# A change to a kernel

A Trainium2 kernel in raw Bass. Each change is traced through the code before it is run; then its result is given, and at the end why.

## The inputs

From the reference program:

~~~python
kernel_name = 'mk_pixart_seq_d4_seqx_r8_6cc8f3'
~~~

The reference program's inputs, by name, type and shape:

~~~text
x: float32 [32, 100, 128]
cond_1024: float32 [32, 128]
ctx_1024: float32 [32, 1444, 128]
L0_xcond_W_mod: float32 [128, 768]
L0_xcond_b_mod: float32 [768]
L0_xcond_W_qkv: float32 [128, 384]
L0_xcond_b_qkv: float32 [384]
L0_xcond_W_proj: float32 [128, 128]
L0_xcond_b_proj: float32 [128]
L0_xcond_W_qc: float32 [128, 128]
L0_xcond_b_qc: float32 [128]
L0_xcond_W_kvc: float32 [128, 256]
L0_xcond_b_kvc: float32 [256]
L0_xcond_W_cproj: float32 [128, 128]
L0_xcond_b_cproj: float32 [128]
L0_xcond_W_mlp1: float32 [128, 512]
L0_xcond_b_mlp1: float32 [512]
L0_xcond_W_mlp2: float32 [512, 128]
L0_xcond_b_mlp2: float32 [128]
L1_xcond_ln1_g: float32 [128]
L1_xcond_ln1_b: float32 [128]
L1_xcond_aff1_w: float32 [128, 256]
L1_xcond_aff1_b: float32 [256]
L1_xcond_ln2_g: float32 [128]
L1_xcond_ln2_b: float32 [128]
L1_xcond_aff2_w: float32 [128, 256]
L1_xcond_aff2_b: float32 [256]
L1_xcond_sa_qw: float32 [128, 128]
L1_xcond_sa_qb: float32 [128]
L1_xcond_sa_kw: float32 [128, 128]
L1_xcond_sa_kb: float32 [128]
L1_xcond_sa_vw: float32 [128, 128]
L1_xcond_sa_vb: float32 [128]
L1_xcond_sa_ow: float32 [128, 128]
L1_xcond_sa_ob: float32 [128]
L1_xcond_ca_qw: float32 [128, 128]
L1_xcond_ca_qb: float32 [128]
L1_xcond_ca_kw: float32 [128, 128]
L1_xcond_ca_kb: float32 [128]
L1_xcond_ca_vw: float32 [128, 128]
L1_xcond_ca_vb: float32 [128]
L1_xcond_ca_ow: float32 [128, 128]
L1_xcond_ca_ob: float32 [128]
L1_xcond_ffn_w1: float32 [128, 512]
L1_xcond_ffn_b1: float32 [512]
L1_xcond_ffn_w2: float32 [512, 128]
L1_xcond_ffn_b2: float32 [128]
L2_xcond_ln_gamma: float32 [128]
L2_xcond_ln_beta: float32 [128]
L2_xcond_Wq: float32 [128, 128]
L2_xcond_Wk: float32 [128, 128]
L2_xcond_Wv: float32 [128, 128]
L2_xcond_router_W: float32 [384, 3]
L2_xcond_router_b: float32 [3]
L2_xcond_e_w1: float32 [3, 384, 256]
L2_xcond_e_b1: float32 [3, 256]
L2_xcond_e_w2: float32 [3, 256, 128]
L2_xcond_e_b2: float32 [3, 128]
L2_xcond_gate_w1: float32 [384, 128]
L2_xcond_gate_b1: float32 [128]
L2_xcond_gate_w2: float32 [128, 128]
L2_xcond_gate_b2: float32 [128]
L2_xcond_out_w: float32 [128, 128]
L2_xcond_out_b: float32 [128]
L3_xcond_adaln_w: float32 [128, 768]
L3_xcond_adaln_b: float32 [768]
L3_xcond_qkv_w: float32 [128, 384]
L3_xcond_qkv_b: float32 [384]
L3_xcond_sa_proj_w: float32 [128, 128]
L3_xcond_sa_proj_b: float32 [128]
L3_xcond_q_w: float32 [128, 128]
L3_xcond_q_b: float32 [128]
L3_xcond_kv_w: float32 [128, 256]
L3_xcond_kv_b: float32 [256]
L3_xcond_ca_proj_w: float32 [128, 128]
L3_xcond_ca_proj_b: float32 [128]
L3_xcond_fc1_w: float32 [128, 512]
L3_xcond_fc1_b: float32 [512]
L3_xcond_fc2_w: float32 [512, 128]
L3_xcond_fc2_b: float32 [128]
~~~

## The kernel

This version passes the check below. Parts that the changes do not touch are left out, as marked.

~~~python
import concourse.bass as bass
from concourse import mybir
from contextlib import ExitStack
F32 = mybir.dt.float32
BF16 = mybir.dt.bfloat16
ACT = mybir.ActivationFunctionType
ALU = mybir.AluOpType
AX = mybir.AxisListType
P = 128
B = 32
N = 100
S = 1444
T = B * N
HEADS = 16
HD = P // HEADS
CH = 4 * N
# ... lines 17 to 19 left out
PAIRS = HEADS // 2
# ... lines 21 to 26 left out
VW = HD + 1
SCALE = float(HD) ** -0.5
UNROLL = 4
LAG = 3
# ... lines 31 to 34 left out
CROWS = HD * len(SLOT_K)
# ... lines 36 to 39 left out
def wait(eng, sem, value):
    if isinstance(value, int) and value <= 0:
        return
    eng.wait_ge(sem, value)
class Batch:
    def __init__(self, i, off, lag):
        self.i, self.off, self.lag = i, off, lag
        self.b, self.s, self.r = i * lag + off, off % lag, i + off // lag
    def prev(self):
        return Batch(self.i, self.off - 1, self.lag)
def tok(buf, c, n=CH):
    return buf[:, bass.ds(c * n, n)]
def bank(g, c):
    return g.ps[:, bass.ds(c * BANK, CH)]
# ... lines 54 to 65 left out
        for k, (w, src) in enumerate(zip(weights, sources)):
            ins = g.nc.tensor.matmul(bank(g, c), w, src(c), start=(k == 0), stop=(k == len(weights) - 1))
        ins.then_inc(full, 1)
def dve_center(g, dve, src, xc, mean_full, centered):
    for c in chunks(dve):
        dve.wait_ge(mean_full, c + 1)
        g.nc.vector.tensor_tensor(tok(xc, c), tok(src, c), bank(g, c), ALU.subtract).then_inc(centered, 1)
# ... lines 73 to 88 left out
def pool_normalize(g, pool, xc, sq, rstd_ready, normed):
    for c in chunks(pool):
        pool.wait_ge(rstd_ready, c + 1)
        g.nc.gpsimd.tensor_tensor(tok(xc, c), tok(xc, c), tok(sq, c), ALU.mult).then_inc(normed, 1)
def dve_modulate(g, dve, xn, mul, add, normed, modulated):
    for c in chunks(dve):
        dve.wait_ge(normed, c + 1)
        for b in batches_of(c):
            g.nc.vector.tensor_scalar(tok(xn, b, N), tok(xn, b, N), mul[:, bass.ds(b, 1)], add[:, bass.ds(b, 1)],
                                      ALU.mult, ALU.add).then_inc(modulated, 1)
def act_split(g, act, f, parts, f_ready, high, rest, middle):
    for c in chunks(act):
        act.wait_ge(f_ready, c + 1)
        g.nc.scalar.activation(parts[:, 0, bass.ds(c * CH, CH)], tok(f, c), ACT.Copy).then_inc(high, 1)
    for c in chunks(act):
        act.wait_ge(rest, c + 1)
        g.nc.scalar.activation(parts[:, 1, bass.ds(c * CH, CH)], tok(f, c), ACT.Copy).then_inc(middle, 1)
def pool_split(g, pool, f, parts, high, rest, middle, low):
    for c in chunks(pool):
        pool.wait_ge(high, c + 1)
        g.nc.gpsimd.tensor_tensor(tok(f, c), tok(f, c), parts[:, 0, bass.ds(c * CH, CH)],
                                  ALU.subtract).then_inc(rest, 1)
    for c in chunks(pool):
        pool.wait_ge(middle, c + 1)
        g.nc.gpsimd.tensor_tensor(parts[:, 2, bass.ds(c * CH, CH)], tok(f, c),
                                  parts[:, 1, bass.ds(c * CH, CH)], ALU.subtract).then_inc(low, 1)
def sp_parts_out(g, sp, parts, dram, low, stored):
    for c in chunks(sp):
        sp.wait_ge(low, c + 1)
        sp.dma_start(dram[:, :, bass.ds(c * CH, CH)], parts[:, :, bass.ds(c * CH, CH)]).then_inc(stored, 16)
# ... lines 119 to 143 left out
def setup_phase(g, x, cond):
    nc = g.nc
    with ExitStack() as st:
# ... lines 147 to 152 left out
        with nc.Block() as block:
# ... lines 154 to 176 left out
            def _(dve):
# ... lines 178 to 180 left out
                nc.vector.tensor_scalar(g.csilu[:, :], g.csilu[:, :], 0.5, 0.5, ALU.mult, ALU.add).then_inc(ccopied, 1)
                dve.wait_ge(ccopied, 2)
                nc.vector.tensor_tensor(g.csilu[:, :], g.csilu[:, :], g.condT[:, :], ALU.mult).then_inc(ccopied, 1)
# ... lines 184 to 220 left out
def permute_phase(g, sb, weights, biases):
    nc = g.nc
    perm, wq, wk, b2 = sb("perm", [P, P]), sb("perm_wq", [P, P]), sb("perm_wk", [P, P]), sb("perm_b", [P, 2])
    out = lambda t: t[:, :].rearrange("p (e d j) -> p e d j", e=2, d=HD)
    src = lambda w: w.rearrange("p (e j d) -> p e d j", e=2, d=HD)
# ... lines 226 to 242 left out
def l1_mod_phase(g, pairs):
    nc = g.nc
    with ExitStack() as st:
        sem = Sems(g, st)
        done = sem("mod_folded")
        with nc.Block() as block:
            @block.vector
            def _(dve):
                n = 0
                for gamma, beta, ln_g, ln_b in pairs:
                    nc.vector.scalar_tensor_tensor(out=beta, in0=gamma, scalar=ln_b, in1=beta,
                                                   op0=ALU.mult, op1=ALU.add).then_inc(done, 1)
                    n += 1
                    dve.wait_ge(done, n)
                    nc.vector.tensor_scalar(gamma, gamma, ln_g, None, ALU.mult).then_inc(done, 1)
                    n += 1
def project_phase(g, src, xn, eps, mod, projections, residual=None, norm=True, attn=None):
    nc = g.nc
    with ExitStack() as st:
# ... lines 262 to 282 left out
        with nc.Block() as block:
# ... lines 284 to 296 left out
            def _(dve):
# ... lines 298 to 305 left out
                for i, (w, bias, dram, scale) in enumerate(projections):
                    for c in chunks(dve):
# ... lines 308 to 310 left out
                        nc.vector.tensor_scalar(tok(sq, c), bank(g, c), bias, scale, ALU.add,
                                                ALU.mult).then_inc(f_ready[i], 1)
# ... lines 313 to 342 left out
def pe_attention_close(g, pe, attn, A):
    pe_linear(g, pe, [attn["w"]], [lambda c: tok(g.oT, c)], A.o_ready, 1, None, A.full)
def dve_attention_close(g, dve, attn, A):
    nc = g.nc
    for c in chunks(dve):
        nc.vector.reciprocal(tok(g.den, c), tok(g.den, c)).then_inc(A.recip, 1)
# ... lines 349 to 353 left out
    else:
        for c in chunks(dve):
            dve.wait_ge(A.bank_read, c + 1)
            for b in batches_of(c):
                nc.vector.scalar_tensor_tensor(out=tok(g.xT, b, N), in0=tok(g.den, b, N),
                                               scalar=attn["gate"][:, bass.ds(b, 1)], in1=tok(g.xT, b, N),
                                               op0=ALU.mult, op1=ALU.add).then_inc(A.gated, 1)
def pool_attention_close(g, pool, A):
    for c in chunks(pool):
        pool.wait_ge(A.recip, c + 1)
        g.nc.gpsimd.tensor_tensor(tok(g.oT, c), tok(g.oT, c), tok(g.den, c), ALU.mult).then_inc(A.divided, 1)
def act_attention_close(g, act, attn, A):
    for c in chunks(act):
        act.wait_ge(A.divided, c + 1)
        g.nc.scalar.activation(tok(g.oT, c), tok(g.oT, c), ACT.Identity, bias=attn["vb"]).then_inc(A.o_ready, 1)
    if attn["gate"] is None:
        return
    for c in chunks(act):
        act.wait_ge(A.full, c + 1)
        g.nc.scalar.activation(tok(g.den, c), bank(g, c), ACT.Identity, bias=attn["b"]).then_inc(A.bank_read, 1)
def mlp_phase(g, attn, eps, mod, w1, b1, w2, b2, gelu, gate):
    nc = g.nc
    with ExitStack() as st:
# ... lines 377 to 380 left out
        hidden = [g.oT, g.den, sq, h2]
# ... lines 382 to 388 left out
        with nc.Block() as block:
# ... lines 390 to 401 left out
            def _(dve):
# ... lines 403 to 411 left out
                                                       in1=tok(g.xT, c), op0=ALU.add, op1=ALU.add).then_inc(x_done, 1)
                else:
                    for c in chunks(dve):
                        dve.wait_ge(y_read, c + 1)
                        for b in batches_of(c):
                            nc.vector.scalar_tensor_tensor(out=tok(g.xT, b, N), in0=tok(xn, b, N),
                                                           scalar=gate[:, bass.ds(b, 1)], in1=tok(g.xT, b, N),
                                                           op0=ALU.mult, op1=ALU.add).then_inc(x_done, 1)
            @block.gpsimd
            def _(pool):
                pool_attention_close(g, pool, A)
                pool_normalize(g, pool, xn, sq, rstd_ready, normed)
            @block.scalar
            def _(act):
                act_attention_close(g, act, attn, A)
                act_square(g, act, xn, sq, centered, squared)
                act_std(g, act, sq, var_read, std_ready)
                for m in range(4):
                    for c in chunks(act):
                        act.wait_ge(h_full[m], c + 1)
                        if m == 0:
                            act.wait_ge(modulated, B)
                        nc.scalar.activation(tok(hidden[m], c), bank(g, c), gelu,
                                             bias=b1[:, m:m + 1]).then_inc(h_ready[m], 1)
                if gate is not None:
                    for c in chunks(act):
                        act.wait_ge(y_full, c + 1)
                        nc.scalar.activation(tok(xn, c), bank(g, c), ACT.Identity, bias=b2).then_inc(y_read, 1)
def self_attention_phase(g, wv, xn):
    nc, ps = g.nc, g.ps
# ... lines 442 to 448 stand in the diff
    with ExitStack() as st:
        sem = Sems(g, st)
        sb = lambda name, shape, dt=F32: st.enter_context(nc.sbuf_tensor(f"{name}_{g.serial}", shape, dt))
        qextra = sb("qextra", [ROWS, PAIRS, 2 * CH], BF16)
        queries = [g.kst[1], g.kst[2], qextra]
        keys = g.kst[0]
        vals = [sb(f"vals{s}", [N, GB, HEADS, VW]) for s in range(LAG)]
        xb = [sb(f"xb{s}", [P, CH]) for s in range(LAG)]
# ... lines 457 to 463 stand in the diff
        v_full, v_read = sem("values_full"), sem("values_read")
        q_loaded, k_loaded, neg_loaded, o_moved = slots("q_loaded"), slots("k_loaded"), slots("negmax_loaded"), slots("o_moved")
        m_full, m_read, neg_steps = sem("max_full"), sem("max_read"), sem("negmax_steps")
        st_full, exp_done, pv_done, o_read = sem("scores_full"), sem("exp_done"), sem("pv_done"), sem("o_read")
        SET_UP = len(O_BANKS) + LAG
# ... lines 469 to 475 stand in the diff
            ins.then_inc(v_full, 1)
        def pe_max(k, t):
            b, s, r = k.b, k.s, k.r
# ... lines 479 to 485 stand in the diff
            for i in range(4):
                h = 4 * (t % 4) + i
                o = M_BANK + BANK * (t % 2) + N * i
                q0, k0 = CH * (h % 2) + N * bb, CH * s + N * bb
                ins = nc.tensor.matmul(ps[0:N, o:o + N], queries[s][0:SROWS, h // 2, q0:q0 + N],
# ... lines 491 to 497 stand in the diff
        def pe_scores(k, n):
            b, s, r = k.b, k.s, k.r
            bb, hf = n // 2, n % 2
            if n == 0:
                wait(g.pe, neg_loaded[s], 16 * MROWS * (r + 1))
            else:
                wait(g.pe, exp_done, H * b + n - 1)
            k0 = CH * s + N * bb
            for jj in range(4):
                o = ST_BANK + (2 * hf + jj // 2) * BANK + 2 * N * (jj % 2)
                both = queries[s][0:ROWS, 4 * hf + jj, 0:2 * CH].rearrange("p (e n) -> p e n", e=2)[:, :, N * bb:N * bb + N]
                ins = nc.tensor.matmul(ps[0:N, o:o + 2 * N].rearrange("p (e n) -> p e n", e=2),
                                       keys[0:ROWS, 4 * hf + jj, k0:k0 + N], both, start=True, stop=True)
            ins.then_inc(st_full, 1)
        def pe_values(k, n):
            b, s, r = k.b, k.s, k.r
            bb, hf = n // 2, n % 2
            if hf == 0:
                wait(g.pe, o_read, GB * b + bb - 1)
            if n == 0:
                wait(g.pe, v_read, b + 1)
            wait(g.pe, exp_done, H * b + n + 1)
            for i in range(8):
                h = 8 * hf + i
                q = 32 * (h % 4)
                o = O_BANKS[bb % 2] + N * (h // 4)
                ins = nc.tensor.matmul(ps[q:q + VW, o:o + N], vals[s][:, bb, h, :], probs[hf][0:N, N * i:N * i + N],
                                       start=(hf == 0 and i < 4), stop=True, skip_group_check=True)
            ins.then_inc(pv_done, 1)
        def pe_group(k3, k2=None):
            done = 0
            for n in range(H):
                pe_scores(k3, n)
                if k2 is not None:
                    for t in range(done, tiles_by(n)):
                        pe_max(k2, t)
                    done = tiles_by(n)
                if n:
                    pe_values(k3, n - 1)
                if k2 is not None and n == TURN_M:
                    pe_turn_max(k2)
                    pe_tokens_values(k2)
            pe_values(k3, H - 1)
        def act_values(k):
            wait(g.act, v_full, k.b + 1)
            nc.scalar.activation(vals[k.s][:, :, :, 0:HD],
# ... lines 544 to 549 stand in the diff
                wait(g.act, pv_done, H * k3.b + max(n - 1, 0))
                src = ps[0:N, (2 * hf) * BANK:(2 * hf + 2) * BANK].rearrange("p (k n) -> p k n", k=2)[:, :, 0:CH]
# ... lines 552 to 557 stand in the diff
            nc.vector.tensor_reduce(maxima[:, t // 4, c:c + 4], ps[0:N, at:at + CH].rearrange("p (h k) -> p h k", h=4),
# ... lines 559 to 579 stand in the diff
            if k3 is None:
                for t in range(MT):
                    dve_max(k2, t)
                dve_negmax(k2)
                return
            done = 0
            for n in range(H):
                if k2 is not None:
                    for t in range(done, tiles_by(n)):
                        dve_max(k2, t)
                    done = tiles_by(n)
                if n % 2 == 0 and n:
                    dve_out(k3, n // 2 - 1)
                if k2 is not None and n == TURN_M:
                    dve_negmax(k2)
            dve_out(k3, GB - 1)
        def pool_tokens(k):
            wait(g.pool, v_full, k.b - LAG + 1)
            nc.gpsimd.tensor_tensor(xb[k.s][:, :], tok(xn, k.b), g.zero[:, 0:1].to_broadcast([P, CH]), ALU.add).then_inc(tokens_ready, 1)
        def sp_stacks(k):
            b, s, r, sp = k.b, k.s, k.r, g.sp
            wait(sp, st_full, H * (b - LAG + 1))
            for slot, part in enumerate(Q_PARTS):
                for e in range(2):
                    src = g.qscr[:, part, bass.ds(b * CH, CH)].rearrange("(j q) n -> q j n", q=16)[8 * e:8 * e + 8]
                    at = 16 * slot + 8 * e
                    sp.dma_start(queries[s][at:at + 8, :, CH * e:CH * e + CH], src).then_inc(q_loaded[s], 16)
            for slot, part in enumerate(K_PARTS):
                src = g.kall[:, part, bass.ds(b * CH, CH)].rearrange("(j q) n -> q j n", q=16)
                sp.dma_start(keys[16 * slot:16 * slot + 16, :, CH * s:CH * s + CH], src).then_inc(k_loaded[s], 16)
        def sp_negmax(k):
            s, sp = k.s, g.sp
            wait(sp, neg_steps, 4 * k.b + 4)
            for e in range(2):
# ... lines 614 to 635 stand in the diff
        with nc.Block() as block:
            @block.tensor
            def _(pe):
                g.pe = pe
                pe.wait_ge(set_up, SET_UP)
                for t in range(MT):
                    pe_max(known(0), t)
                pe_turn_max(known(0))
                pe_tokens_values(known(0))
                pe_group(known(0), known(1))
                for i in range(loops):
                    for u in range(1, LAG + 1):
                        pe_group(at(i, u), at(i, u + 1))
                pe_group(known(G - 1))
            @block.scalar
            def _(act):
                g.act = act
                act.wait_ge(set_up, SET_UP)
                act_values(known(0))
                act_group(known(0), known(1))
                for i in range(loops):
# ... lines 657 to 662 stand in the diff
                nc.vector.memset(qextra[:, :, :], 0.0).then_inc(cleared, 1)
                for o in O_BANKS:
                    nc.vector.memset(ps[:, o:o + CH], 0.0).then_inc(set_up, 1)
                for s in range(LAG):
                    nc.vector.memset(vals[s][:, :, :, HD:VW], 1.0).then_inc(set_up, 1)
                dve_group(None, known(0))
                dve_group(known(0), known(1))
                for i in range(loops):
                    for u in range(1, LAG + 1):
                        dve_group(at(i, u), at(i, u + 1))
                dve_group(known(G - 1))
            @block.gpsimd
            def _(pool):
                g.pool = pool
                for b in range(LAG):
                    pool_tokens(known(b))
                for b in range(LAG, G):
                    pool_tokens(known(b))
            @block.sync
            def _(sp):
                g.sp = sp
                sp_stacks(known(0))
                sp_stacks(known(1))
                sp_negmax(known(0))
                sp.wait_ge(cleared, 1)
                for b in range(G):
                    if b == 1:
                        for i in range(loops - 1):
                            for u in range(1, LAG + 1):
                                sp_group(at(i, u), at(i, u + 1), at(i, u + 2))
# ... lines 693 to 699 stand in the diff
        self.b = i * lag + u
    def k(self, ahead):
        u = self.u + ahead
        if not self.looped and not 0 <= u < B:
            return None
        return Batch(self.i, u, self.lag)
def ring_tables(kt_tiles, skips):
    place, at = {}, 0
    order = []
    for kt, tiles in enumerate(kt_tiles):
        for tile in tiles:
            if tile in skips:
                at += 1
            place[tile] = at
            order.append(tile)
            at += 1
    assert at % 3 == 0
    older = {}
    for tile in order:
        same = [t for t in order if place[t] % 3 == place[tile] % 3]
        i = same.index(tile)
        older[tile] = [(t, 0) for t in reversed(same[:i])] + [(t, -1) for t in reversed(same)]
    return place, older
def cross_attention_phase(g, wk, kb, wv, normed):
    nc, ps = g.nc, g.ps
    kts = KTS
    KT = len(kts)
    H2 = 2 * KT
    widths, starts = [482, 482, 480], [0, 482, 964]
    MT = HEADS * 3
# ... lines 730 to 743 left out
    with ExitStack() as st:
        sem = Sems(g, st)
        sb = lambda name, shape, dt=F32: st.enter_context(nc.sbuf_tensor(f"{name}_{g.serial}", shape, dt))
        vals = [sb(f"vals{s}", [P, KT, HEADS, VW]) for s in range(LAG)]
        probs = [[sb(f"probs{i}{hf}", [P, 8 * N]) for hf in range(2)] for i in range(2)]
        spare = sb("spare", [1, 2])
        osb = [sb(f"osb{s}", [P, CH]) for s in range(LAG)]
        maxima = sb("maxima", [N, MT])
        rowmax = sb("rowmax", [N, HEADS])
        nparts = sb("nparts", [HEADS, 3, N], BF16)
# ... lines 754 to 761 left out
        slots = lambda name: [sem(f"{name}{s}") for s in range(LAG)]
        ctx_loaded, ctx_ready = slots("ctx_loaded"), sem("ctx_ready")
# ... lines 764 to 766 left out
        k_written, k_loaded = slots("k_written"), slots("k_loaded")
        qst_loaded, neg_loaded = slots("qstack_loaded"), slots("negmax_loaded")
        m_full, m_read, rowmax_ready, neg_steps = sem("max_full"), sem("max_read"), sem("rowmax_ready"), sem("negmax_steps")
        t_full = sem("turn_full")
        st_full, exp_done, pv_done = sem("scores_full"), sem("exp_done"), sem("pv_done")
        o_read, o_moved = sem("o_read"), slots("o_moved")
# ... lines 773 to 775 left out
        def slot_rows(s, e, first, n):
            return g.kscr[s].rearrange("(e r d) (j n) -> e (d j) r n", e=2, d=HD, j=PAIRS)[e, :, first:first + n]
        def max_tile(slot, x):
            return (slot.k(1), x + MAX_A) if x < MT - MAX_A else (slot.k(2), x - (MT - MAX_A))
        def prep_batch(slot, name):
            return slot.k(2) if name[0] == "V" else slot.k(3)
        def pe_ring_free(slot, tile):
            for t, back in older[tile]:
                if t == "turn":
                    k = slot.k(1 + back)
                    if k is not None:
                        wait(g.pe, neg_steps, 4 * (k.b + 1))
# ... lines 788 to 793 left out
                else:
                    k = slot.k((1 if t < MT - MAX_A else 2) + back)
                    if k is not None:
                        wait(g.pe, m_read, MT * k.b + (t + MAX_A) % MT + 1)
# ... lines 798 to 827 left out
        def pe_max(slot, x):
# ... lines 829 to 832 left out
            if t == 0:
                wait(g.pe, k_loaded[s], 16 * (r + 1))
# ... lines 835 to 841 left out
        def pe_turn_max(slot):
# ... lines 843 to 848 left out
            nc.tensor.transpose(ps[0:HEADS, at:at + N], rowmax[:, :], g.ident[0:N, 0:N]).then_inc(t_full, 1)
        def pe_scores(k, n):
            b, s, r = k.b, k.s, k.r
            kt, hf = n // 2, n % 2
            if n == 0:
                wait(g.pe, neg_loaded[s], 16 * 6 * (r + 1))
# ... lines 855 to 860 left out
        def pe_values(k, kt):
            b, s, r = k.b, k.s, k.r
            if kt == 0:
                wait(g.pe, o_read, b)
                wait(g.pe, p_read, S1 * b + PREP_INDEX["V2"] + 1)
            wait(g.pe, exp_done, H2 * b + 2 * kt + 2)
            for hf in range(2):
                for e in range(2):
                    for jj in range(4):
                        h, q = 8 * e + 4 * hf + jj, 32 * jj
                        o = O_BANK + N * (2 * e + hf)
                        ins = nc.tensor.matmul(ps[q:q + VW, o:o + N], vals[s][:, kt, h, :],
# ... lines 873 to 876 left out
        def pe_slot(slot):
            k, before = slot.k(0), slot.k(-1)
            for kt in range(KT):
# ... lines 880 to 884 left out
                if kt == 0 and before is not None:
                    pe_values(before, KT - 1)
# ... lines 887 to 894 left out
        def act_prep(slot, name):
# ... lines 896 to 912 left out
            else:
# ... lines 914 to 917 left out
                ins = nc.scalar.activation(vals[s][:, k0:k0 + full, :, 0:HD],
                                           ps[:, at:at + 128 * full].rearrange("p (k h d) -> p k h d", k=full, h=HEADS),
                                           ACT.Copy)
                if i == 2:
                    n = kts[-1]
                    ins = nc.scalar.activation(vals[s][0:n, KT - 1, :, 0:HD],
                                               ps[0:n, at + 384:at + 512].rearrange("p (h d) -> p h d", h=HEADS),
# ... lines 925 to 962 left out
        def dve_max(slot, x):
# ... lines 964 to 967 left out
            wait(dve, m_full, MT * k.b + t + 1)
# ... lines 969 to 973 left out
            nc.vector.reduce_max(maxima[:, col:col + 1], ps[0:N, at:at + widths[c]], AX.X).then_inc(m_read, 1)
        def dve_rowmax(k):
            dve = g.dve
            wait(dve, m_read, MT * (k.b + 1))
# ... lines 978 to 980 left out
        def dve_negmax(k):
            b, dve = k.b, g.dve
            at = bank_of("turn")
            top, rest = ps[0:HEADS, at:at + N], ps[0:HEADS, at + N:at + 2 * N]
            p = k.prev()
            wait(dve, t_full, b + 1)
            wait(dve, neg_loaded[p.s], 16 * 6 * (p.r + 1))
            nc.vector.tensor_scalar(nparts[:, 0, :], top, -1.0, None, ALU.mult).then_inc(neg_steps, 1)
            wait(dve, neg_steps, 4 * b + 1)
            nc.vector.scalar_tensor_tensor(out=rest, in0=top, scalar=-1.0, in1=nparts[:, 0, :],
                                           op0=ALU.mult, op1=ALU.subtract).then_inc(neg_steps, 1)
            wait(dve, neg_steps, 4 * b + 2)
            nc.vector.tensor_copy(nparts[:, 1, :], rest).then_inc(neg_steps, 1)
            wait(dve, neg_steps, 4 * b + 3)
            nc.vector.tensor_tensor(nparts[:, 2, :], rest, nparts[:, 1, :], ALU.subtract).then_inc(neg_steps, 1)
        def dve_out(k):
            wait(g.dve, pv_done, KT * (k.b + 1))
            nc.vector.tensor_copy(osb[k.s][:, :], ps[:, O_BANK:O_BANK + CH]).then_inc(o_read, 1)
        def dve_slot(slot):
            before, k1, k4 = slot.k(-1), slot.k(1), slot.k(4)
            for x in range(MT):
                dve_max(slot, x)
                if x == 2 and before is not None:
                    dve_out(before)
                if x == MT - MAX_A - 1 and k1 is not None:
# ... lines 1006 to 1008 left out
                if normed and k4 is not None:
                    if 4 <= x < 4 + KT:
                        dve_stats(k4, x - 4)
                    if x == MT - 8:
                        dve_aggregate(k4)
                    if x == MT - 3:
                        dve_ctx_rstd(k4)
        def pool_copy(out, src):
            return nc.gpsimd.tensor_tensor(out, src, g.zero[0:src.shape[0], 0:1].to_broadcast(list(src.shape)), ALU.add)
        def pool_norm(k):
# ... lines 1019 to 1022 left out
            for step, (column, op) in enumerate(((meanvar[:, :, 0:1], ALU.subtract), (rstd[:, :].unsqueeze(2), ALU.mult))):
                if step:
                    wait(pool, ctx_ready, 4 * b + 2)
                nc.gpsimd.tensor_tensor(ctok[s][:, 0:last, :], ctok[s][:, 0:last, :],
                                        column[:, 0:last, :].to_broadcast([P, last, P]), op).then_inc(ctx_ready, 1)
                nc.gpsimd.tensor_tensor(ctok[s][0:n, last, :], ctok[s][0:n, last, :],
                                        column[0:n, last, :].to_broadcast([n, P]), op).then_inc(ctx_ready, 1)
        def pool_split_keys(k):
# ... lines 1031 to 1033 left out
            p = k.prev()
# ... lines 1035 to 1037 left out
            nc.gpsimd.tensor_tensor(kf[:, :], kf[:, :], parts[:, 0, :], ALU.subtract).then_inc(split, 1)
# ... lines 1039 to 1041 left out
            nc.gpsimd.tensor_tensor(parts[:, 2, :], kf[:, :], parts[:, 1, :], ALU.subtract).then_inc(parts_ready, 1)
        def pool_slot(slot):
            k3, k4 = slot.k(3), slot.k(4)
            if k3 is not None:
                pool_split_keys(k3)
            if normed and k4 is not None:
                pool_norm(k4)
        def sp_load_ctx(k):
# ... lines 1050 to 1053 left out
            sp.dma_start(ctok[s][:, 0:full, :], g.ctx[bass.ds(b, 1), 0:128 * full, :].rearrange("a (k p) c -> p (a k) c", p=P)).then_inc(ctx_loaded[s], 16)
            sp.dma_start(ctok[s][0:kts[-1], full, :], g.ctx[bass.ds(b, 1), 128 * full:S, :].rearrange("a p c -> p (a c)")).then_inc(ctx_loaded[s], 16)
        def sp_stacks(k):
# ... lines 1057 to 1060 left out
            sp.dma_start(g.kst[s][:, :, :].rearrange("p j n -> p (j n)"), g.kscr[s]).then_inc(k_loaded[s], 16)
            for e in range(2):
                for part, (first, copies) in enumerate(Q_SLOTS):
                    for slot in range(first, first + copies):
                        at = QHALF * e + HD * slot
                        sp.dma_start(g.qst[s][at:at + HD, :, N * e:N * e + N],
                                     g.qx[bass.ds(b, 1), e, part].rearrange("a (d j) n -> (a d) j n", j=PAIRS)).then_inc(qst_loaded[s], 16)
        def sp_negmax(k):
            b, s, r = k.b, k.s, k.r
            sp = g.sp
            wait(sp, neg_steps, 4 * b + 4)
            for e in range(2):
                for part in range(3):
                    at = QHALF * e + CROWS + part
                    sp.dma_start(g.qst[s][at:at + 1, :, N * e:N * e + N], nparts[8 * e:8 * e + 8, part, :]).then_inc(neg_loaded[s], 16)
# ... lines 1076 to 1082 left out
        def sp_out(k):
            b, s, r = k.b, k.s, k.r
            sp = g.sp
            wait(sp, o_read, b + 1)
            sp.dma_start(g.oscr[s], osb[s][:, :]).then_inc(o_moved[s], 16)
            wait(sp, o_moved[s], 144 * r + 16)
            src = g.oscr[s].rearrange("(c r) (a n) -> a c r n", r=32, n=N)
            for a in range(4):
                sp.dma_start(g.oT[32 * a:32 * a + 32, bass.ds(b * N, N)], src[a, :, 0:HD, :]).then_inc(o_moved[s], 16)
                sp.dma_start(g.den[32 * a:32 * a + 32, bass.ds(b * N, N)],
                             src[a, :, HD:HD + 1, :].to_broadcast([4, HD, N])).then_inc(o_moved[s], 16)
        def sp_slot(slot):
# ... lines 1095 to 1098 left out
            if slot.k(-1) is not None:
                sp_out(slot.k(-1))
# ... lines 1101 to 1105 left out
        known = lambda b: Slot(0, b, LAG, False)
        looped = lambda i, u: Slot(i, u, LAG, True)
        first = known(0).k(0)
        with nc.Block() as block:
# ... lines 1110 to 1135 left out
            def _(dve):
                g.dve = dve
                nc.vector.memset(ps[:, O_BANK:O_BANK + CH], 0.0).then_inc(ones, 1)
                for s in range(LAG):
                    nc.vector.memset(vals[s][:, KT - 1, :, :], 0.0).then_inc(zeros, 1)
                    nc.vector.memset(vals[s][:, 0:KT - 1, :, HD:VW], 1.0).then_inc(ones, 1)
                    dve.wait_ge(zeros, s + 1)
                    nc.vector.memset(vals[s][0:kts[-1], KT - 1, :, HD:VW], 1.0).then_inc(ones, 1)
# ... lines 1144 to 1175 left out
            def _(sp):
# ... lines 1177 to 1194 left out
                sp_out(known(B - 1).k(0))
                for s in range(LAG):
                    sp.wait_ge(o_moved[s], 144 * len(range(s, B, LAG)))
def l2_query_phase(g, nx, u, gamma, beta, eps, wq, wkT):
    nc = g.nc
    with ExitStack() as st:
# ... lines 1201 to 1206 left out
        with nc.Block() as block:
# ... lines 1208 to 1214 left out
            def _(dve):
# ... lines 1216 to 1218 left out
                for c in chunks(dve):
                    dve.wait_ge(normed, c + 1)
                    nc.vector.tensor_scalar(tok(nx, c), tok(nx, c), gamma, beta, ALU.mult, ALU.add).then_inc(affine, 1)
# ... lines 1222 to 1234 left out
def l2_attention_phase(g, u):
    nc, ps = g.nc, g.ps
# ... lines 1237 to 1239 left out
    with ExitStack() as st:
        sem = Sems(g, st)
        sb = lambda name, shape, dt=F32: st.enter_context(nc.sbuf_tensor(f"{name}_{g.serial}", shape, dt))
# ... lines 1243 to 1253 left out
        def sp_load(sp, k):
            b, s, r = k.b, k.s, k.r
            wait(sp, e_full, b - LAG + 1)
            sp.dma_start(ctok[s][:, 0:full, :], g.ctx[bass.ds(b, 1), 0:128 * full, :].rearrange("a (k p) c -> p (a k) c", p=P)).then_inc(ctx_loaded[s], 16)
            sp.dma_start(ctok[s][0:kts[-1], full, :], g.ctx[bass.ds(b, 1), 128 * full:S, :].rearrange("a p c -> p (a c)")).then_inc(ctx_loaded[s], 16)
# ... lines 1259 to 1305 left out
        def dve_scores(dve, k):
# ... lines 1307 to 1311 left out
            nc.vector.tensor_scalar(nmx[s][:, :], mx[s][:, :], -1.0, None, ALU.mult).then_inc(nmx_done, 1)
        def dve_normalize_weights(dve, k):
# ... lines 1314 to 1317 left out
            nc.vector.tensor_scalar(pq[s][:, :], pq[s][:, :], inv[s][:, 0:1], None, ALU.mult).then_inc(p_norm, 1)
# ... lines 1319 to 1331 left out
        def dve_out(dve, k):
            b, s, r = k.b, k.s, k.r
            wait(dve, e_full, b + 1)
            nc.vector.tensor_copy(g.oT[:, bass.ds(b * N, N)], ps[:, E_BANK:E_BANK + N]).then_inc(e_read, 1)
        def pool_query(pool, k):
            b, s, r = k.b, k.s, k.r
            wait(pool, s_full, b - 1)
            nc.gpsimd.tensor_tensor(ub[s][:, :], u[:, bass.ds(b * N, N)], g.zero[:, 0:1].to_broadcast([P, N]), ALU.add).then_inc(u_ready, 1)
        at = lambda i, off: Batch(i, off, LAG)
        known = lambda b: Batch(0, b, LAG)
# ... lines 1342 to 1401 left out
def l2_experts_phase(g, nx, w):
    nc = g.nc
    E = 3
    with ExitStack() as st:
        sem = Sems(g, st)
        sb = lambda name: st.enter_context(nc.sbuf_tensor(f"{name}_{g.serial}", [P, T], F32))
        probs = [sb(f"router{e}") for e in range(E)]
        top, h0, h1, routed, term = sb("top"), sb("h0"), sb("h1"), sb("routed"), sb("term")
        ev = g.den
        anchor = lambda c: g.condT[:, bass.ds(c * 4, 4)].unsqueeze(2).to_broadcast([P, 4, N])
# ... lines 1412 to 1420 left out
        o_full, o_read, x_done = sem("delta_full"), sem("delta_read"), sem("x_done")
        with nc.Block() as block:
            @block.tensor
            def _(pe):
                pe_linear(g, pe, [w["wv"]], [lambda c: tok(g.oT, c)], None, 1, None, ev_full)
                free = ev_read
                for e in range(E):
                    pe_linear(g, pe, [w["router"][:, k, e:e + 1].to_broadcast([P, P]) for k in range(3)], combined,
# ... lines 1429 to 1465 left out
            def _(dve):
# ... lines 1467 to 1469 left out
                for c in chunks(dve):
                    dve.wait_ge(r_read[1], c + 1)
                    nc.vector.tensor_tensor(tok(top, c), tok(probs[0], c), tok(probs[1], c), ALU.max).then_inc(top1, 1)
                for c in chunks(dve):
                    dve.wait_ge(r_read[2], c + 1)
                    dve.wait_ge(top1, c + 1)
                    nc.vector.tensor_tensor(tok(top, c), tok(top, c), tok(probs[2], c), ALU.max).then_inc(top2, 1)
                for c in chunks(dve):
                    dve.wait_ge(top2, c + 1)
                    for e in range(E):
                        nc.vector.tensor_tensor(tok(probs[e], c), tok(probs[e], c), tok(top, c), ALU.subtract).then_inc(less, 1)
                for c in chunks(dve):
                    dve.wait_ge(exped, E * (c + 1))
                    nc.vector.tensor_tensor(tok(top, c), tok(probs[0], c), tok(probs[1], c), ALU.add).then_inc(sum1, 1)
                for c in chunks(dve):
                    dve.wait_ge(sum1, c + 1)
                    nc.vector.tensor_tensor(tok(top, c), tok(top, c), tok(probs[2], c), ALU.add).then_inc(sum2, 1)
                for c in chunks(dve):
                    dve.wait_ge(sum2, c + 1)
                    nc.vector.reciprocal(tok(top, c), tok(top, c)).then_inc(inv, 1)
                for c in chunks(dve):
                    dve.wait_ge(inv, c + 1)
                    for e in range(E):
                        nc.vector.tensor_tensor(tok(probs[e], c), tok(probs[e], c), tok(top, c), ALU.mult).then_inc(weights, 1)
                for e in range(E):
                    for c in chunks(dve):
# ... lines 1496 to 1499 left out
                        nc.vector.scalar_tensor_tensor(out=tok(routed if e == 0 else term, c), in0=bank(g, c),
                                                       scalar=w["b2"][:, e:e + 1], in1=tok(probs[e], c),
                                                       op0=ALU.add, op1=ALU.mult).then_inc(y_read[e], 1)
                for c in chunks(dve):
                    dve.wait_ge(o_full, c + 1)
                    dve.wait_ge(added[E - 1], c + 1)
                    nc.vector.scalar_tensor_tensor(out=tok(term, c), in0=bank(g, c), scalar=w["ob"], in1=tok(h1, c),
                                                   op0=ALU.add, op1=ALU.mult).then_inc(o_read, 1)
                for c in chunks(dve):
                    dve.wait_ge(o_read, c + 1)
# ... lines 1510 to 1548 left out
def transformer_layer(g, a, pre, names, eps, l1):
    nc = g.nc
    with ExitStack() as st:
        g.serial += 1
        sb = lambda name, shape: st.enter_context(nc.sbuf_tensor(f"{name}_{pre}", shape, F32))
# ... lines 1554 to 1609 left out
def router_layer(g, a):
    nc = g.nc
    get = lambda n: a[f"L2_xcond_{n}"]
    with ExitStack() as st:
        sb = lambda name, shape: st.enter_context(nc.sbuf_tensor(f"{name}_L2", shape, F32))
# ... lines 1615 to 1623 left out
        rb = load("rb", get("router_b").rearrange("(a e) -> a e", a=1).to_broadcast([P, 3]), [P, 3])
        w1 = load("ew1", get("e_w1").rearrange("e (k p) r -> p (e k) r", p=P), [P, 9, 2 * P])
        b1 = load("eb1", get("e_b1").rearrange("e (r p) -> p (e r)", p=P), [P, 6])
        w2 = load("ew2", get("e_w2").rearrange("e (k p) h -> p (e k) h", p=P), [P, 6, P])
        b2 = load("eb2", get("e_b2").rearrange("e p -> p e"), [P, 3])
        g1, gb1 = load("g1", weight(get("gate_w1")), [P, 3, P]), load("gb1", row(get("gate_b1")), [P, 1])
        g2, gb2 = load("g2", get("gate_w2"), [P, P]), load("gb2", row(get("gate_b2")), [P, 1])
        ow, ob = load("ow", get("out_w"), [P, P]), load("ob", row(get("out_b")), [P, 1])
        load_phase(g, loads, [])
        with ExitStack() as s2:
            sem = Sems(g, s2)
            turned, copied = sem("wk_turned"), sem("wk_copied")
            with nc.Block() as block:
                @block.tensor
                def _(pe):
                    nc.tensor.transpose(g.ps[:, 0:P], wk[:, :], g.ident[:, :]).then_inc(turned, 1)
                @block.vector
                def _(dve):
                    dve.wait_ge(turned, 1)
                    nc.vector.tensor_copy(wkT[:, :], g.ps[:, 0:P]).then_inc(copied, 1)
        nx = sb("nx", [P, T])
        l2_query_phase(g, nx, g.den, gamma[:, 0:1], beta[:, 0:1], 1e-5, wq[:, :], wkT[:, :])
        l2_attention_phase(g, g.den)
        l2_experts_phase(g, nx, dict(wv=wv[:, :], router=router, rb=rb, w1=w1[:].rearrange("p (e k) r -> p e k r", e=3),
                                     b1=b1, w2=w2[:].rearrange("p (e k) r -> p e k r", e=3), b2=b2, g1=g1, gb1=gb1[:, 0:1],
                                     g2=g2[:, :], gb2=gb2[:, 0:1], out=ow[:, :], ob=ob[:, 0:1]))
def program(nc, a, out, layers=(0, 1, 2, 3)):
    g = Ctx()
    g.nc, g.serial = nc, 0
    g.ctx = a["ctx_1024"]
    g.qscr = nc.dram_tensor("q_parts", (P, 3, T), BF16).ap()
# ... lines 1655 to 1661 stand in the diff
        g.ps = st.enter_context(nc.psum_tensor("ps", [P, 8 * BANK], F32))
        g.xT, g.oT, g.den = sb("xT", [P, T]), sb("oT", [P, T]), sb("den", [P, T])
        g.ident, g.meaner = sb("ident", [P, P]), sb("meaner", [P, P])
        g.eps6, g.zero = sb("eps6", [P, 1]), sb("zero", [P, 1])
        g.condT, g.csilu = sb("condT", [P, B]), sb("csilu", [P, B])
        setup_phase(g, a["x"], a["cond_1024"])
        n0 = dict(qkv="W_qkv", bqkv="b_qkv", o="W_proj", bo="b_proj", q="W_qc", bq="b_qc", kv="W_kvc", bkv="b_kvc",
                  co="W_cproj", bco="b_cproj", w1="W_mlp1", b1="b_mlp1", w2="W_mlp2", b2="b_mlp2", wmod="W_mod", bmod="b_mod")
        n3 = dict(qkv="qkv_w", bqkv="qkv_b", o="sa_proj_w", bo="sa_proj_b", q="q_w", bq="q_b", kv="kv_w", bkv="kv_b",
                  co="ca_proj_w", bco="ca_proj_b", w1="fc1_w", b1="fc1_b", w2="fc2_w", b2="fc2_b", wmod="adaln_w", bmod="adaln_b")
        if 0 in layers:
            transformer_layer(g, a, "L0", n0, 1e-6, False)
        if 1 in layers:
            transformer_layer(g, a, "L1", {}, 1e-5, True)
        if 2 in layers:
            router_layer(g, a)
        if 3 in layers:
            transformer_layer(g, a, "L3", n3, 1e-6, False)
        output_phase(g, out)
def kernel(**inputs):
    import numpy as _np
    import concourse.bacc as _bacc
    from concourse import mybir as _mybir
    from concourse.bass_utils import run_bass_kernel_spmd as _run
    nc = _bacc.Bacc("TRN2", target_bir_lowering=False, num_devices=1)
    arrays, handles = {}, {}
    for name, value in inputs.items():
        arr = _np.ascontiguousarray(value)
        arrays[f"in_{name}_dram"] = arr
        handles[name] = nc.dram_tensor(f"in_{name}_dram", arr.shape, _mybir.dt.from_np(arr.dtype), kind="ExternalInput").ap()
    out = nc.dram_tensor("out_0_dram", (B, N, P), _mybir.dt.float32, kind="ExternalOutput").ap()
# ... lines 1693 to 1695 left out
~~~

## The check

Each version is built for the chip and then run in the instruction-level simulator with its race detector on. The run must end, and the outputs must be finite and agree with the reference within bounds. A version can fail by a data race, a semaphore race, a deadlock, NaN or inf, wrong values, a read of memory that it has not written, or a refusal by the build. The simulator fills memory that was never written with NaN and refuses most reads of bytes that still belong to an earlier tile.

## Change 1, to the kernel above

~~~diff
--- before.py
+++ after.py
@@ -442,7 +442,8 @@
     GB, G = CH // N, NCH
     H = 2 * GB
     MT = GB * HEADS // 4
-    LAST_M, TURN_M = 5, 5
+    LAST_M, TURN_M = 3, 3
+    OUT_N, BACK_N = 1, 4
     LD = 16 * SLOTS
     ST_BANK, O_BANKS, M_BANK = 0, (4 * BANK, 7 * BANK), 5 * BANK
     V_BANK = M_BANK + BANK
@@ -457,7 +458,6 @@
         probs = [sb(f"probs{s}", [P, 8 * N]) for s in range(2)]
         osb = [sb(f"osb{s}", [P, HEADS // 4, GB, N]) for s in range(LAG)]
         maxima = sb("maxima", [N, GB, HEADS])
-        negmax = sb("negmax", [HEADS, CH])
         nparts = sb("nparts", [HEADS, 3, CH], BF16)
         slots = lambda name: [sem(f"{name}{s}") for s in range(LAG)]
         set_up, cleared, tokens_ready = sem("set_up"), sem("extra_stack_cleared"), sem("tokens_ready")
@@ -469,7 +469,7 @@
         tiles_by = lambda n: min(MT, -(-MT * (n + 1) // LAST_M))
         def pe_tokens_values(k):
             wait(g.pe, tokens_ready, k.b + 1)
-            wait(g.pe, m_read, (MT + 1) * k.b + MT)
+            wait(g.pe, m_read, MT * (k.b + 1))
             for bb in range(GB):
                 ins = nc.tensor.matmul(ps[0:N, V_BANK + P * bb:V_BANK + P * bb + P], xb[k.s][:, N * bb:N * bb + N],
                                        wv, start=True, stop=True)
@@ -479,7 +479,8 @@
             if t == 0:
                 wait(g.pe, k_loaded[s], LD * (r + 1))
                 wait(g.pe, q_loaded[s], 2 * LD * (r + 1))
-            wait(g.pe, m_read, (MT + 1) * b + max(t - 1, 0))
+                wait(g.pe, neg_steps, 4 * b)
+            wait(g.pe, m_read, MT * b + max(t - 1, 0))
             if t == 1:
                 wait(g.pe, v_read, b)
             bb = t // 4
@@ -491,7 +492,7 @@
                                        keys[0:SROWS, h // 2, k0:k0 + N], start=True, stop=True)
             ins.then_inc(m_full, 1)
         def pe_turn_max(k):
-            wait(g.pe, m_read, (MT + 1) * k.b + MT)
+            wait(g.pe, m_read, MT * (k.b + 1))
             for bb in range(GB):
                 ins = nc.tensor.transpose(ps[0:HEADS, M_BANK + N * bb:M_BANK + N * bb + N], maxima[:, bb, :], g.ident[0:N, 0:N])
             ins.then_inc(m_full, 1)
@@ -544,6 +545,7 @@
                                  ps[0:N, V_BANK:V_BANK + GB * P].rearrange("p (b h d) -> p b h d", b=GB, h=HEADS),
                                  ACT.Copy).then_inc(v_read, 1)
         def act_group(k3, k2=None):
+            before = Batch(0, k3.b - 1, LAG) if k3.b else None
             for n in range(H):
                 hf = n % 2
                 wait(g.act, st_full, H * k3.b + n + 1)
@@ -552,6 +554,10 @@
                 nc.scalar.activation(probs[hf][0:N, :].rearrange("p (k n) -> p k n", k=2), src, ACT.Exp).then_inc(exp_done, 1)
                 if k2 is not None and n == TURN_M + 1:
                     act_values(k2)
+                if before is not None and n == OUT_N:
+                    act_out(before)
+                if before is not None and n == BACK_N:
+                    act_back(before)
         def dve_max(k, t):
             wait(g.dve, m_full, (MT + 1) * k.b + t + 1)
             at, c = M_BANK + BANK * (t % 2), 4 * (t % 4)
@@ -559,21 +565,22 @@
                                     AX.X, ALU.max).then_inc(m_read, 1)
         def dve_negmax(k):
             b, dve = k.b, g.dve
+            top = ps[0:HEADS, M_BANK:M_BANK + CH]
+            p = k.prev()
             wait(dve, m_full, (MT + 1) * (b + 1))
-            wait(dve, neg_steps, 4 * b)
-            nc.vector.tensor_scalar(negmax[:, :], ps[0:HEADS, M_BANK:M_BANK + CH], -1.0, None, ALU.mult).then_inc(m_read, 1)
-            wait(dve, m_read, (MT + 1) * (b + 1))
-            p = k.prev()
             wait(dve, neg_loaded[p.s], 16 * MROWS * (p.r + 1))
-            nc.vector.tensor_copy(nparts[:, 0, :], negmax[:, :]).then_inc(neg_steps, 1)
+            nc.vector.tensor_scalar(nparts[:, 0, :], top, -1.0, None, ALU.mult).then_inc(neg_steps, 1)
             wait(dve, neg_steps, 4 * b + 1)
-            nc.vector.tensor_tensor(negmax[:, :], negmax[:, :], nparts[:, 0, :], ALU.subtract).then_inc(neg_steps, 1)
+            nc.vector.scalar_tensor_tensor(out=top, in0=top, scalar=-1.0, in1=nparts[:, 0, :],
+                                           op0=ALU.mult, op1=ALU.subtract).then_inc(neg_steps, 1)
             wait(dve, neg_steps, 4 * b + 2)
-            nc.vector.tensor_copy(nparts[:, 1, :], negmax[:, :]).then_inc(neg_steps, 1)
+            nc.vector.tensor_copy(nparts[:, 1, :], top).then_inc(neg_steps, 1)
             wait(dve, neg_steps, 4 * b + 3)
-            nc.vector.tensor_tensor(nparts[:, 2, :], negmax[:, :], nparts[:, 1, :], ALU.subtract).then_inc(neg_steps, 1)
+            nc.vector.tensor_tensor(nparts[:, 2, :], top, nparts[:, 1, :], ALU.subtract).then_inc(neg_steps, 1)
         def dve_out(k, bb):
             wait(g.dve, pv_done, H * k.b + 2 * bb + 2)
+            if bb == 0 and k.r:
+                wait(g.dve, o_moved[k.s], 160 * (k.r - 1) + 144)
             o = O_BANKS[bb % 2]
             nc.vector.tensor_copy(osb[k.s][:, :, bb, :], ps[:, o:o + CH].rearrange("p (a n) -> p a n", n=N)).then_inc(o_read, 1)
         def dve_group(k3, k2=None):
@@ -614,22 +621,26 @@
                 for part in range(3):
                     at = SROWS + 3 * e + part
                     sp.dma_start(queries[s][at:at + 1, :, CH * e:CH * e + CH], nparts[e:HEADS:2, part, :]).then_inc(neg_loaded[s], 16)
-        def sp_out(k):
-            b, s, r, sp = k.b, k.s, k.r, g.sp
-            wait(sp, o_read, GB * (b + 1))
-            sp.dma_start(g.oself[s], osb[s][:, :, :, :].rearrange("p a b n -> p (a b n)")).then_inc(o_moved[s], 16)
-            wait(sp, o_moved[s], 144 * r + 16)
-            src = g.oself[s].rearrange("(c r) (a n) -> a c r n", r=32, n=CH)
-            for a in range(4):
-                sp.dma_start(g.oT[32 * a:32 * a + 32, bass.ds(b * CH, CH)], src[a, :, 0:HD, :]).then_inc(o_moved[s], 16)
-                sp.dma_start(g.den[32 * a:32 * a + 32, bass.ds(b * CH, CH)],
-                             src[a, :, HD:HD + 1, :].to_broadcast([4, HD, CH])).then_inc(o_moved[s], 16)
+        def act_out(k):
+            b, s, r, act = k.b, k.s, k.r, g.act
+            wait(act, o_read, GB * (b + 1))
+            for c in range(4):
+                q = 32 * c
+                act.dma_start(g.oself[s].rearrange("(a c d) n -> c d a n", c=4, d=HD)[c],
+                              osb[s][q:q + HD, :, :, :].rearrange("p a b n -> p a (b n)")).then_inc(o_moved[s], 16)
+                act.dma_start(g.dself[s].rearrange("(a c) n -> c a n", c=4)[c:c + 1],
+                              osb[s][q + HD:q + VW, :, :, :].rearrange("p a b n -> p a (b n)")).then_inc(o_moved[s], 16)
+        def act_back(k):
+            b, s, r, act = k.b, k.s, k.r, g.act
+            wait(act, o_moved[s], 160 * r + 128)
+            act.dma_start(g.oT[:, bass.ds(b * CH, CH)], g.oself[s]).then_inc(o_moved[s], 16)
+            act.dma_start(g.den[:, bass.ds(b * CH, CH)],
+                          g.dself[s].unsqueeze(1).to_broadcast([HEADS, HD, CH])).then_inc(o_moved[s], 16)
         def sp_group(k3, k2, k1):
             if k1 is not None:
                 sp_stacks(k1)
             if k2 is not None:
                 sp_negmax(k2)
-            sp_out(k3)
         at = lambda i, off: Batch(i, off, LAG)
         known = lambda b: Batch(0, b, LAG) if b < G else None
         loops = (G - 2) // LAG
@@ -657,6 +668,8 @@
                     for u in range(1, LAG + 1):
                         act_group(at(i, u), at(i, u + 1))
                 act_group(known(G - 1))
+                act_out(known(G - 1))
+                act_back(known(G - 1))
             @block.vector
             def _(dve):
                 g.dve = dve
@@ -693,7 +706,7 @@
                     if not 1 <= b <= LAG * (loops - 1):
                         sp_group(known(b), known(b + 1), known(b + 2))
                 for s in range(LAG):
-                    sp.wait_ge(o_moved[s], 144 * len(range(s, G, LAG)))
+                    sp.wait_ge(o_moved[s], 160 * len(range(s, G, LAG)))
 class Slot:
     def __init__(self, i, u, lag, looped):
         self.i, self.u, self.lag, self.looped = i, u, lag, looped
@@ -1655,7 +1668,8 @@
     g.kall = nc.dram_tensor("k_parts", (P, 3, T), BF16).ap()
     g.qx = nc.dram_tensor("cross_q_parts", (B, 2, PARTS, HALF, N), BF16).ap()
     g.kscr = [nc.dram_tensor(f"ctx_k_stack{s}", (P, PAIRS * S), BF16).ap() for s in range(LAG)]
-    g.oself = [nc.dram_tensor(f"o_self_sums{s}", (P, 4 * CH), F32).ap() for s in range(LAG)]
+    g.oself = [nc.dram_tensor(f"o_self_sums{s}", (P, CH), F32).ap() for s in range(LAG)]
+    g.dself = [nc.dram_tensor(f"o_self_totals{s}", (HEADS, CH), F32).ap() for s in range(LAG)]
     g.oscr = [nc.dram_tensor(f"o_sums{s}", (P, CH), F32).ap() for s in range(LAG)]
     with ExitStack() as st:
         sb = lambda name, shape: st.enter_context(nc.sbuf_tensor(name, shape, F32))
~~~

### Trace

1. The hunks in order.
   - Constants: TURN_M and LAST_M go from 5 to 3; OUT_N=1 and BACK_N=4 are new.
   - SBUF `negmax` is removed.
   - `m_read` now counts 16 per batch, not 17 (`pe_tokens_values`, `pe_max`, `pe_turn_max`). `pe_max` at t=0 gains a wait on `neg_steps`.
   - `act_group` gains `before`, `act_out` and `act_back`.
   - `dve_negmax` works in PSUM `top` (bank 5, partitions 0-15).
   - `dve_out` gains a wait on `o_moved`.
   - `sp_out` becomes `act_out`/`act_back` on the scalar queue, through `g.oself` (128,400) and the new `g.dself` (16,400).
   - The last SP wait uses 160 per batch.

2. Sizes: CH=400, GB=4, G=8, H=8, MT=16, LAG=3, loops=2. `tiles_by` gives 6, 11, 16 at n=0, 1, 2, so all max tiles are issued before the turn at n=3. DVE uses the same table.

3. Counts of `m_read`: only `dve_max` increments it now, 16 per batch. For tile t of batch b the wait is 16b+max(t-1,0), which means tile t-2 of the same bank has been read. For t=1 in bank 6, `wait(g.pe, v_read, b)` covers the earlier values. For t=0 in bank 5, the earlier user is `dve_negmax(b-1)`, whose four steps end at neg_steps=4b. The new wait asks for exactly that. It closes bank 5.

4. Are the operands of `dve_negmax` legal? Step 2 has `out=top, in0=top`, fp32 PSUM, and `in1=nparts[:, 0, :]` in SBUF: one PSUM tensor input, a 4-byte PSUM write. The Trainium skill's PSUM page allows that. The bf16 outputs go to SBUF. The value is -max minus its bf16 head, as before. Each step waits on the one before (4b+1, 4b+2, 4b+3). The `nparts` overwrite waits on `neg_loaded[p.s]`, still ahead of step 1; for b=0, r=-1 gives 0 and the wait is skipped. The next user of `top` is gated by step 3's wait.

5. Can the turn at n=3 deadlock? In group k, PE does scores(3), values(2), then the transposes, which need m_read=16(b+1). DVE has done all maxima by n=2, then `dve_out(k,0)` on pv_done=8b+2. PE issues values(1) at n=2 right after the tiles. DVE then reaches `dve_negmax` at n=3. ACT needs v_full at n=4, which PE gives at n=3. No cycle appears.

6. Removing `sp_out` takes away SP's o_read wait and its o_moved wait. `sp_stacks(b+2)` still waits st_full 8b, which covers the last readers of the slot, since matmuls complete in program order and the max tiles precede the scores. `sp_negmax` waits its own neg_steps. The removed waits also protected `osb` and `oself` reuse, so those must now rest on the new lines.

7. Shapes of the new DMAs. `osb[s][q:q+8]` viewed as [8,4,400] goes to `oself` viewed "(a c d) n -> c d a n", item c: [8,4,400]. Head h sits at quadrant h%4 and column block h//4, so row (a,c,d) is 8h+d, as intended. The totals are [1,4,400] into `dself` as [1,4,400]. `act_back` broadcasts [16,1,400] to [16,8,400] for 128 rows of `den`; the removed code likewise gave a [4,8,400] source to 32 rows. All 128 rows of `oself` and 16 of `dself` are written before being read: 4+4 DMAs, and the wait at 160r+128.

8. Is that wait sound? For batch b in slot s with round r, earlier rounds issued 160r in all and this round has issued 128. The threshold equals everything issued, so it needs all of it. The final wait, 160 times 3, 3 and 2, is also a full total. Batches 0 to 6 are moved in groups 1 to 7 and batch 7 after the last group, so none is missed.

9. Now the DVE wait, `wait(g.dve, o_moved[k.s], 160 * (k.r - 1) + 144)`. First trip: k=3, s=0, r=1, threshold 144. Batch 0 gave 128 by its eight `act_out` DMAs; then `act_back(0)` issued two DMAs back to back, oT and den, each +16 on `o_moved[0]`, with nothing between. 144 is 128 plus 16 of 32. Either DMA can supply it, or eight engine increments of each. The Trainium skill's DMA page says completion is not FIFO per issuing engine and that two DMAs in flight sharing one semaphore can satisfy a wait before a given one has landed. So different increments can meet this wait. For `osb` alone it is enough, since 128 is already past.

10. Does anything else order the second back? `act_out(3)` writes `oself[0]` and `dself[0]`, which `act_back(0)` reads. ACT waits only `o_read` 16, which depends on `dve_out(3,0)` and so on the 144. The `o_moved` waits ACT makes between are on `o_moved[1]` and `o_moved[2]`. So one of the two batch-0 backs may still be unfinished when its DRAM source is overwritten. Middle trips k=4 and 5 use the same 144; k=6 and 7 (r=2) use 304 out of 320. The same gap remains there.

11. Would it hang? `act_back(k-3)` is issued in group k-2 at n=4, before DVE reaches group k n=2, so the wait is met. Values would come out right on usual timing; the fault is one of order.

12. Ranking. The ambiguous wait at k=3 is met first, as DVE must pass it before `act_out(3)` can issue; the DRAM overwrite of `oself`/`dself` follows from it. The forecast is a report on the semaphore wait, with a data race on the DRAM scratch as the alternative. A pass remains possible only if the detector treats the two DMAs of one queue as completing in order.

Verdict before the run: it fails with a semaphore race (chance of passing: 17 in 100).

### Result

The version failed with a semaphore race.

~~~text
SemaphoreRace: DVE (I-2960) waits for semaphore $114 o_moved0_56 >= 144, which can be met by Activation (I-2482) (incremented it to 144) and also by Activation (I-2483) (incremented it to 160): on hardware the wait may pass after either.
~~~

## Trying a fix

Step 9 found it: DVE's wait for `o_moved0_56` >= 144 at batch 3 is `160 * (k.r - 1) + 144`, while I-2482 and I-2483 are the two DMAs of `act_back(0)`. The wait must count both, 160 per round. That also closes step 10's overwrite of `oself` and `dself`, and the later 304.

~~~diff
--- before.py
+++ after.py
@@ -581,5 +581,5 @@
             wait(g.dve, pv_done, H * k.b + 2 * bb + 2)
             if bb == 0 and k.r:
-                wait(g.dve, o_moved[k.s], 160 * (k.r - 1) + 144)
+                wait(g.dve, o_moved[k.s], 160 * k.r)
             o = O_BANKS[bb % 2]
             nc.vector.tensor_copy(osb[k.s][:, :, bb, :], ps[:, o:o + CH].rearrange("p (a n) -> p a n", n=N)).then_inc(o_read, 1)
~~~

At r=1 and r=2 the wait becomes 160 and 320, every increment issued on that slot so far. The next ones come from `act_out(k)`, held by `o_read` until after this wait, so none can stand in. Both reads of the scratch are then over before it is overwritten. `act_back(k-3)` was issued in group k-2, so no cycle appears. The remaining risk is a hidden second fault in the new DMA views or the PSUM work in `dve_negmax`. Chance of passing: 88 in 100.

The patched version passed the check.

The run confirms that with `160 * k.r` no report remains; the patched version was not run on a chip. The patch cures the fault, and the same wait holds `act_out(k)` off the scratch. "The wait must count both" is too strong: for `osb` alone, a separate semaphore for `act_out`'s DMAs would do, and a wait for the backs in `act_out` would then guard the scratch. What is given up is overlap of `dve_out` with unfinished backs.

## Why change 1 failed

When several DMAs in flight increment one semaphore, a wait for at least a count is safe from an uncounted increment only if that increment is ordered after the wait or after the counted ones; the second back's is neither. The Trainium skill's DMA page supports it: completion is not FIFO per issuing engine. Before the change SP's wait inside `sp_out` came ahead of its later `sp_stacks`, and so protected `osb`.

On a chip `osb` is safe, because `act_back` issues only after 128. However, 144 leaves one back DMA possibly unfinished, and nothing else holds `act_out(3)` from overwriting the DRAM it reads. Harm is possible by the code, though it needs a long delay (not run).

The trace in hindsight. The forecast was right, and steps 9 and 10 decided it and hold. Step 11's "right on usual timing" is a guess that no run shows. The message does not name step 10's overwrite of `oself` and `dself`.

To carry over. When several DMAs in flight increment one semaphore, check each wait against everything issued on it by then: a threshold short of that total is safe only if each increment it does not count is ordered after the wait or after the increments it counts. Also check that each scratch buffer's readers are waited for in full before it is rewritten.
